# A change to a kernel

A Trainium2 kernel in Tile. Each change is traced through the code before it is run; then its result is given, and at the end why.

## The inputs

From the reference program:

~~~python
kernel_name = 'mk_adaln_d1_jaxref_r8_f4a0f6'
~~~

The reference program's inputs, by name, type and shape:

~~~text
L0_attn_x: float32 [2, 1024, 256]
L0_attn_Wq: float32 [256, 2048]
L0_attn_bq: float32 [2048]
L0_attn_Wk: float32 [256, 2048]
L0_attn_bk: float32 [2048]
L0_attn_Wv: float32 [256, 2048]
L0_attn_bv: float32 [2048]
L0_attn_Wo: float32 [2048, 256]
L0_attn_bo: float32 [256]
L0_ffn_wq_gate: int32 [704, 256]
L0_ffn_s_gate: float32 [704]
L0_ffn_wq_up: int32 [704, 256]
L0_ffn_s_up: float32 [704]
L0_ffn_wq_down: int32 [256, 704]
L0_ffn_s_down: float32 [256]
L0_c: float32 [2, 256]
L0_wmod: float32 [256, 1536]
~~~

## The kernel

This version passes the check below.

~~~python
from contextlib import ExitStack
import numpy as np
import concourse.bass as bass
import concourse.tile as tile
from concourse import mybir
from concourse.bass import ts
from concourse.masks import make_identity
from concourse._compat import with_exitstack
F32 = mybir.dt.float32
I32 = mybir.dt.int32
AF = mybir.ActivationFunctionType
ALU = mybir.AluOpType
PSUM = bass.MemoryType.PSUM
P = 128
B, S, D = 2, 1024, 256
H, DH = 16, 128
HID = 704
NT = S // P
KC = D // P
HG = 2
NG = H // HG
NF = (HID + P - 1) // P
FULL = (HID // P) * P
QB = 512
NB = S // QB
EPS = 1e-5
ZERO_POINT = 128.0
SCALE = DH ** -0.5
MASKED = -1e37
FLT_MAX = float(np.finfo(np.float32).max)
@with_exitstack
def adaln_block(ctx: ExitStack, tc: tile.TileContext, a, cos_d, sin_d, out):
    nc = tc.nc
    pool = lambda name, bufs, **k: ctx.enter_context(tc.tile_pool(name=name, bufs=bufs, **k))
    const = pool("const", 1)
    small = pool("small", 6)
    xnp = pool("xn", 4)
    fpool = pool("f", 2)
    rot = pool("rot", 2)
    ps_a = pool("ps_a", 2, space=PSUM)
    ps_o = pool("ps_o", 1, space=PSUM)
    ps_y = pool("ps_y", 1, space=PSUM)
    ps_sc = pool("ps_sc", 2, space=PSUM)
    x = [const.tile([P, NT, D], F32, name=f"x{b}") for b in range(B)]
    x_d = a["L0_attn_x"]
    R_BQ, R_BK, R_BV = 0, H, 2 * H
    cols = const.tile([P, 3 * H], F32, name="cols")
    sc = const.tile([P, B, KC], F32, name="sc")
    wmod = fpool.tile([P, 2, KC, 2 * D], F32, tag="f", name="wmod")
    wga = fpool.tile([P, KC, 2 * D], F32, tag="f", name="wga")
    def load_x(b, t, n, eng):
        eng.dma_start(x[b][:, t : t + n, :], x_d[b, :, t : t + n, :])
    nc.scalar.dma_start(sc, a["L0_c"])
    for n in range(KC):
        load_x(0, 2 * n, 2, nc.sync)
        half = slice(n * D, (n + 1) * D)
        nc.sync.dma_start(wmod[:, 0, :, half], a["L0_wmod"][0, :, :, half])
    nc.scalar.dma_start(cols, a["biases"])
    ident = const.tile([P, P], F32, name="ident")
    make_identity(nc, ident)
    ones = const.tile([P, P], F32, name="ones")
    nc.gpsimd.memset(ones, 1.0)
    warm_ps = ps_sc.tile([P, S], F32, tag="sc", name="warm_ps")
    for n in range(12):
        nc.tensor.matmul(warm_ps[:, :P], ones, ones, start=True, stop=True)
    warm = const.tile([P, 1], F32, name="warm")
    nc.scalar.activation(warm, ones[:, :1], AF.Silu)
    eps_t = const.tile([P, 1], F32, name="eps_t")
    nc.gpsimd.memset(eps_t, EPS)
    mask = const.tile([P, NT, P], F32, name="mask")
    nc.gpsimd.memset(mask, 0.0)
    nc.gpsimd.affine_select(
        out=mask[:, NT - 1, :],
        in_=mask[:, NT - 1, :],
        compare_op=ALU.is_ge,
        fill=MASKED,
        base=0,
        pattern=[[-1, P]],
        channel_multiplier=1,
    )
    modT = const.tile([P, 4, KC, B], F32, name="modT")
    gate = {
        (n, b): const.tile([P, D], F32, name=f"g{n}{b}") for n in ("a", "b") for b in range(B)
    }
    bo_bc = const.tile([P, D], F32, name="bo_bc")
    bvacc = const.tile([P, D], F32, name="bvacc")
    def modulation(which, pool, tag):
        pm = pool.tile([P, 512], F32, tag=tag, name=f"pm{which}")
        for n in range(2):
            for f in range(KC):
                at = (n * KC + f) * B
                for k in range(KC):
                    nc.tensor.matmul(
                        pm[:, at : at + B],
                        wmod[:, which // 2, k, n * D + f * P : n * D + (f + 1) * P],
                        sc[:, :, k],
                        start=(k == 0),
                        stop=(k == KC - 1),
                    )
        for n in range(2):
            nc.vector.tensor_scalar(
                modT[:, which + n].rearrange("p f b -> p (f b)"),
                pm[:, n * KC * B : (n + 1) * KC * B],
                float(n),
                None,
                ALU.add,
            )
    dram = pool("dram", 1, space=bass.MemoryType.DRAM)
    grow_d = dram.tile([B, 2 * D], F32, name="grow_d")
    def gates():
        pg = ps_a.tile([P, 512], F32, tag="a", name="pg")
        for k in range(KC):
            nc.tensor.matmul(pg[:B], sc[:, :, k], wga[:, k, :], start=(k == 0), stop=(k == KC - 1))
        sgn = rot.tile([P, QB], F32, tag="r1", name="sgn")[:B]
        nc.vector.tensor_scalar(sgn, pg[:B], 0.0, 2.0, ALU.is_ge, ALU.mult)
        mag = rot.tile([P, QB], F32, tag="r1", name="mag")[:B]
        nc.vector.tensor_scalar(mag, pg[:B], -1.0, None, ALU.mult)
        nc.vector.scalar_tensor_tensor(mag, pg[:B], 0.25, mag, ALU.max, ALU.max)
        nc.vector.scalar_tensor_tensor(mag, sgn, -1.0, mag, ALU.add, ALU.mult)
        nc.scalar.dma_start(grow_d, mag)
        for b in range(B):
            for m, n in enumerate(("a", "b")):
                nc.scalar.dma_start(
                    gate[n, b], grow_d[b : b + 1, m * D : (m + 1) * D].to_broadcast([P, D])
                )
    hpool = pool("hT", 1)
    wpool = pool("w", 2)
    vpool = pool("v", 2)
    qkpool = pool("qk", 2)
    ppool = pool("p", 3)
    ptpool = pool("pT", 1)
    opool = pool("attnT", 2)
    cos_t = hpool.tile([P, S], F32, tag="cs0", name="cos_t")
    sin_t = hpool.tile([P, S], F32, tag="cs1", name="sin_t")
    stats = {}
    def ln_stats(b, name, t):
        if t == 0:
            stats[b, name] = (
                small.tile([P, NT, 2], F32, tag="mv", name=f"mv_{name}{b}", bufs=2),
                small.tile([P, NT], F32, tag="rstd", name=f"rstd_{name}{b}", bufs=2),
            )
        st = small.tile([P, 6], F32, tag="st", name=f"st_{name}{b}_{t}")
        nc.vector.bn_stats(st, x[b][:, t, :])
        nc.vector.bn_aggr(stats[b, name][0][:, t, :], st)
    def ln_sqrt(b, name, t0, t1):
        mv, rstd = stats[b, name]
        nc.scalar.activation(rstd[:, t0:t1], mv[:, t0:t1, 1], AF.Sqrt, bias=eps_t)
    xns = {}
    def ln_scale(b, name, blk, part=range(4)):
        mv, rstd = stats[b, name]
        part = [4 * blk + j for j in part]
        some = slice(part[0], part[-1] + 1)
        nc.vector.reciprocal(rstd[:, some], rstd[:, some])
        for t in part:
            xn = xnp.tile([P, D], F32, tag="xn", name=f"xn_{name}{b}_{t}")
            nc.vector.tensor_scalar(
                xn, x[b][:, t, :], mv[:, t, 0:1], rstd[:, t : t + 1], ALU.subtract, ALU.mult
            )
            xns[b, name, t] = xn
    def ln_turn(b, name, blk, which, dest, split=False):
        for f in range(KC):
            pt = ps_a.tile([P, 512], F32, tag="a", name=f"ptx_{name}{b}_{blk}_{f}")
            for j in range(4):
                nc.tensor.transpose(
                    pt[:, ts(j, P)], xns[b, name, 4 * blk + j][:, ts(f, P)], ident
                )
            shift, scale = (modT[:, which + n, f, b : b + 1] for n in range(2))
            if split and f:
                nc.scalar.activation(dest[:, f, :], pt, AF.Identity, bias=shift, scale=scale)
            else:
                nc.vector.tensor_scalar(dest[:, f, :], pt, scale, shift, ALU.mult, ALU.add)
    wT = {
        n: const.tile([P, KC, w], F32, name=f"w{n}T")
        for n, w in (("gate", FULL), ("up", FULL), ("last", P))
    }
    wdT = [const.tile([P, NF, D], F32, name=f"wdT{b}") for b in range(B)]
    raws, sbc = {}, {}
    def ffn_scale_load():
        t = fpool.tile([P, 2 * HID], F32, tag="f", name="s_bc")
        nc.scalar.dma_start(t, a["scales"][:, : 2 * HID].to_broadcast([P, 2 * HID]))
        sbc.update(gate=t[:, :FULL], up=t[:, FULL : 2 * FULL], last=t[:, 2 * FULL :])
    def ffn_weight_load(n):
        if n == "gate":
            t = fpool.tile([P, KC * 2 * HID], I32, tag="f", name="raw")
            at = 0
            for m, w in (("gate", FULL), ("up", FULL), ("last", P)):
                raws[m] = t[:, at : at + KC * w].rearrange("p (k h) -> p k h", k=KC)
                at += KC * w
        nc.scalar.dma_start(raws[n], a[f"wq_{n}"])
    def ffn_weight_scale(n, k):
        nc.vector.scalar_tensor_tensor(
            wT[n][:, k, :], raws[n][:, k, :], -ZERO_POINT, sbc[n], ALU.add, ALU.mult
        )
    def ffn_down_load():
        raws["down"] = fpool.tile([P, NF, D], I32, tag="f", name="raw_down")
        nc.scalar.dma_start(raws["down"], a["wq_down"])
        sbc["down"] = xnp.tile([P, D], F32, tag="xn", name="s_down")
        nc.scalar.dma_start(sbc["down"], a["scales"][:, 2 * HID :].to_broadcast([P, D]))
    def ffn_down_scale(b, c):
        if c == 0:
            sd = sbc["down", b] = xnp.tile([P, D], F32, tag="xn", name=f"sd{b}")
            nc.vector.tensor_tensor(sd, sbc["down"], gate["b", b], ALU.mult)
        nc.vector.scalar_tensor_tensor(
            wdT[b][:, c : c + 2, :],
            raws["down"][:, c : c + 2, :],
            -ZERO_POINT,
            sbc["down", b].unsqueeze(1).to_broadcast([P, 2, D]),
            ALU.add,
            ALU.mult,
        )
    hT = {}
    def new_hT(b, blk):
        hT[b, blk] = hpool.tile([P, KC, QB], F32, tag=f"hT{blk}", name=f"hT{b}_{blk}")
        return hT[b, blk]
    def load_w(b, g, n):
        t = wpool.tile([P, KC, HG * DH], F32, tag=f"w{n}", name=f"w{n}_{b}{g}")
        nc.sync.dma_start(
            t, a[f"L0_attn_W{n}"][g]
        )
        weights[b, g][n] = t
    def load_proj(b, g):
        weights[b, g] = {}
        for n in ("q", "k", "v"):
            load_w(b, g, n)
    def load_out(b, g):
        t = wpool.tile([P, HG, D], F32, tag="wo", name=f"wo_{b}{g}")
        nc.sync.dma_start(
            t, a["L0_attn_Wo"][g]
        )
        if b == 0:
            for h in range(HG):
                c = R_BV + g * HG + h
                bw = small.tile([P, D], F32, tag="bw", name=f"bw_{g}{h}", bufs=2)
                nc.gpsimd.tensor_scalar(bw, t[:, h, :], cols[:, c : c + 1], None, ALU.mult)
                nc.gpsimd.tensor_tensor(bvacc, bvacc, bw, ALU.add)
        for h in range(HG):
            nc.gpsimd.tensor_tensor(t[:, h, :], t[:, h, :], gate["a", b], ALU.mult)
        weights[b, g]["o"] = t
    gbo = {}
    def bias_row():
        pb = ps_a.tile([P, 512], F32, tag="a", name="pbias")
        nc.tensor.matmul(pb[:, :D], ones, bvacc, start=True, stop=True)
        nc.vector.tensor_tensor(bo_bc, pb[:, :D], bo_bc, ALU.add)
        for b in range(B):
            gbo[b] = const.tile([P, D], F32, name=f"gbo{b}")
            nc.gpsimd.tensor_tensor(gbo[b], gate["a", b], bo_bc, ALU.mult)
    def add_bias(b, t):
        nc.gpsimd.tensor_tensor(x[b][:, t, :], x[b][:, t, :], gbo[b], ALU.add)
    vs, qks, outs, dens, rdens, probs, pTs = {}, {}, {}, {}, {}, {}, {}
    weights = {}
    def project_v(b, g, t):
        if t == 0:
            vs[b, g] = vpool.tile([P, NT, HG * DH], F32, tag="v", name=f"v_{b}{g}")
        pv = ps_a.tile([P, 512], F32, tag="a", name=f"pv_{b}{g}{t}")
        for j in range(2):
            n, r = divmod(t + j, QB // P)
            for k in range(KC):
                nc.tensor.matmul(
                    pv[:, ts(j, HG * DH)],
                    hT[b, n][:, k, ts(r, P)],
                    weights[b, g]["v"][:, k, :],
                    start=(k == 0),
                    stop=(k == KC - 1),
                )
        nc.scalar.copy(vs[b, g][:, t : t + 2, :].rearrange("p t d -> p (t d)"), pv)
    def project_qk(u, s, n):
        b, g, h = u
        head = g * HG + h
        if n == 0:
            qks[u, s] = qkpool.tile([P, S], F32, tag=f"{s}T", name=f"{s}T_{b}{g}{h}")
        dst = qks[u, s]
        pq = ps_a.tile([P, 512], F32, tag="a", name=f"p{s}_{b}{g}{h}{n}")
        for k in range(KC):
            nc.tensor.matmul(
                pq,
                weights[b, g][s][:, k, ts(h, DH)],
                hT[b, n][:, k, :],
                start=(k == 0),
                stop=(k == KC - 1),
            )
        c = (R_BQ if s == "q" else R_BK) + head
        sl, half = ts(n, QB), DH // 2
        r1 = rot.tile([P, QB], F32, tag="r1", name=f"r1_{s}{b}{g}{h}{n}")
        for to, of in ((slice(0, half), slice(half, DH)), (slice(half, DH), slice(0, half))):
            nc.scalar.activation(r1[to], pq[of], AF.Identity, bias=cols[of, c : c + 1])
        nc.gpsimd.tensor_tensor(r1, r1, sin_t[:, sl], ALU.mult)
        def rest():
            nc.vector.scalar_tensor_tensor(
                dst[:, sl], pq, cols[:, c : c + 1], cos_t[:, sl], ALU.add, ALU.mult
            )
            nc.gpsimd.tensor_tensor(dst[:, sl], dst[:, sl], r1, ALU.add)
        held.append(rest)
    held = []
    def release():
        for rest in held:
            rest()
        held.clear()
    def score(u, i):
        b, g, h = u
        tag = f"{b}{g}{h}{i}"
        qT, kT = qks[u, "q"], qks[u, "k"]
        L = (i + 1) * P
        if i == 0:
            dens[u] = small.tile([P, NT], F32, tag="den", name=f"den_{tag}", bufs=3)
            rdens[u] = small.tile([P, NT], F32, tag="rden", name=f"rden_{tag}", bufs=3)
        ps = ps_sc.tile([P, S], F32, tag="sc", name=f"ps_{tag}")
        for c in range(0, L, 512):
            e = min(L, c + 512)
            nc.tensor.matmul(ps[:, c:e], qT[:, ts(i, P)], kT[:, c:e], start=True, stop=True)
        nmax = small.tile([P, 1], F32, tag="nmax", name=f"nmax_{tag}")
        nc.vector.tensor_tensor_reduce(
            ps[:, :L],
            ps[:, :L],
            mask[:, NT - 1 - i :, :].rearrange("p t k -> p (t k)"),
            -SCALE,
            FLT_MAX,
            ALU.add,
            ALU.min,
            nmax,
        )
        return ps, nmax
    def expo(u, i, ps, nmax):
        b, g, h = u
        tag = f"{b}{g}{h}{i}"
        L = (i + 1) * P
        p = ppool.tile([P, S], F32, tag="p", name=f"p_{tag}")
        nc.scalar.activation(
            p[:, :L], ps[:, :L], AF.Exp, bias=nmax, scale=-1.0, accum_out=dens[u][:, i : i + 1]
        )
        probs[u, i] = p
    t32 = [const.tile([P, 4, 4, 4 * (j + 1), 32], F32, name=f"t32_{j}") for j in range(NB)]
    def turned(u, i):
        b, g, h = u
        blk, j = divmod(i, 4)
        p = probs.pop((u, i))
        nc.vector.transpose(
            t32[blk][:, :, j, : i + 1, :].rearrange("p c k b -> p k c b"),
            p[:, : (i + 1) * P].rearrange("p (k c a) -> p k c a", c=4, a=32),
        )
        if j < 3:
            return
        pT = ptpool.tile(
            [P, 4, 4, 4 * (blk + 1), 32], F32, tag=f"pT{blk}", name=f"pT_{b}{g}{h}{blk}"
        )
        pTs[u, blk] = pT
        for c in range(4):
            for r in range(4):
                nc.sync.dma_start(pT[ts(c, 32), r], t32[blk][ts(r, 32), c])
    pos = {}
    def values(u, blk, k0, k1):
        b, g, h = u
        if blk == 0 and k0 == 0:
            outs[u] = opool.tile([P, S], F32, tag="o", name=f"o_{b}{g}{h}")
        if k0 == 0:
            pos[u, blk] = ps_o.tile([P, 512], F32, tag="o", name=f"po_{b}{g}{h}{blk}")
        po = pos[u, blk]
        last = 4 * blk + 3
        pT = pTs[u, blk].rearrange("p r i k b -> p i r k b")
        for k in range(k0, k1):
            off = max(0, k - 4 * blk)
            nc.tensor.matmul(
                po[:, off * P :],
                vs[b, g][:, k, ts(h, DH)],
                pT[:, off:, :, k, :],
                start=(k == 0),
                stop=(k == last),
            )
        if k1 == last + 1:
            nc.scalar.copy(outs[u][:, ts(blk, QB)], po)
    banks = [(ps_y, "y"), (ps_o, "o"), (ps_a, "a"), (ps_a, "a")]
    turn = [0]
    def bank(name):
        pool, tag = banks[turn[0] % 4]
        turn[0] += 1
        return pool.tile([P, 512], F32, tag=tag, name=name)
    def project_out(u, t, late=False):
        b, g, h = u
        if t % 4 == 0:
            nc.vector.reciprocal(rdens[u][:, t : t + 4], dens[u][:, t : t + 4])
        name = f"py_{b}{g}{h}{t}"
        py = bank(name) if late else ps_y.tile([P, 512], F32, tag="y", name=name)
        nc.tensor.matmul(
            py[:, :D], outs[u][:, ts(t, P)], weights[b, g]["o"][:, h, :], start=True, stop=True
        )
        nc.vector.scalar_tensor_tensor(
            x[b][:, t, :], py[:, :D], rdens[u][:, t : t + 1], x[b][:, t, :], ALU.mult, ALU.add
        )
    h2s, gTs = {}, {}
    def new_h2(b, blk):
        tag = (f"hT{blk}", f"cs{blk}")[b]
        h2s[b, blk] = hpool.tile([P, KC, QB], F32, tag=tag, name=f"h2_{b}{blk}")
        return h2s[b, blk]
    def hidden(b, blk, c, late=True):
        if c == 0:
            gTs[b, blk] = fpool.tile([P, NF, QB], F32, tag="f", name=f"gT_{b}{blk}")
        last = c == NF - 1
        if late:
            pg = ps_sc.tile([P, S], F32, tag="sc", name=f"pgu_{b}{blk}{c}")
            pgs = [pg[:, ts(j, QB)] for j in range(2)]
        else:
            pgs = [
                ps_a.tile([P, 512], F32, tag="a", name=f"pgu_{b}{blk}{c}{j}") for j in range(2 - last)
            ]
        for pg, n in zip(pgs, ("gate",) if last else ("gate", "up")):
            for k in range(KC):
                nc.tensor.matmul(
                    pg,
                    wT["last"][:, k, :] if last else wT[n][:, k, ts(c, P)],
                    h2s[b, blk][:, k, :],
                    start=(k == 0),
                    stop=(k == KC - 1),
                )
        sg = ppool.tile([P, QB], F32, tag="p", name=f"sg_{b}{blk}{c}")
        if last:
            m = HID - FULL
            nc.scalar.activation(sg[m:], pgs[0][:m], AF.Silu)
            nc.vector.tensor_tensor(gTs[b, blk][:m, c, :], sg[m:], pgs[0][m:], ALU.mult)
        else:
            nc.scalar.activation(sg, pgs[0], AF.Silu)
            nc.vector.tensor_tensor(gTs[b, blk][:, c, :], sg, pgs[1], ALU.mult)
    def down(b, blk, j):
        t = blk * 4 + j
        pd = bank(f"pd_{b}{t}")
        for c in range(NF):
            m = min(P, HID - c * P)
            nc.tensor.matmul(
                pd[:, :D],
                gTs[b, blk][:m, c, ts(j, P)],
                wdT[b][:m, c, :],
                start=(c == 0),
                stop=(c == NF - 1),
            )
        yo = rot.tile([P, D], F32, tag="r1", name=f"yo_{b}{t}")
        nc.vector.tensor_tensor(yo, pd[:, :D], x[b][:, t, :], ALU.add)
        nc.sync.dma_start(out[b, ts(t, P), :], yo)
    units = [(b, g, h) for b in range(B) for g in range(NG) for h in range(HG)]
    N = len(units)
    def extras(n, i):
        if n == 0 and i == 2:
            gates()
        if n == 0 and i == 4:
            load_out(0, 0)
        if n == 0 and i == 6:
            modulation(2, ps_a, "a")
        if n == 2 and i == 7:
            ffn_scale_load()
        for m, name in ((3, "gate"), (5, "up"), (6, "last")):
            if n == m and i == 7:
                ffn_weight_load(name)
            if n == m + 1 and i in (2, 5):
                ffn_weight_scale(name, i // 4)
        if n in (4, 8) and i == 7:
            for t in range(4):
                load_x(1, n - 4 + t, 1, nc.scalar)
        if n == 10 and i == 7:
            ffn_down_load()
        if n in (11, 12) and i in (1, 3, 5):
            ffn_down_scale(n - 11, i - 1)
        if n == 13:
            ln_stats(1, "a", i)
        if n == 14 and i == 1:
            ln_sqrt(1, "a", 0, NT)
        for m, b, name in ((14, 1, "a"), (30, 0, "b")):
            if n == m and 2 <= i < 6:
                ln_scale(b, name, 0, (i - 2,))
            if n == m and i in (6, 7):
                if i == 6:
                    dest = new_hT(1, 0) if b else new_h2(0, 0)
                    ln_turn(b, name, 0, 0 if b else 2, dest)
                ln_scale(b, name, 1, ((0, 1), (2, 3))[i - 6])
            if n == m + 1 and i == 0:
                dest = new_hT(1, 1) if b else new_h2(0, 1)
                ln_turn(b, name, 1, 0 if b else 2, dest)
        if n == 14 and i == 5:
            bias_row()
        if n == 15:
            add_bias(0, i)
        if n == 20:
            add_bias(1, i)
        if n == 28:
            ln_stats(0, "b", i)
        if n == 29 and i == 1:
            ln_sqrt(0, "b", 0, NT)
    with tc.manual_schedule():
        nc.scalar.activation(
            sc.rearrange("p b k -> p (b k)"), sc.rearrange("p b k -> p (b k)"), AF.Silu
        )
        nc.scalar.activation(warm, eps_t, AF.Sqrt)
        weights[0, 0] = {}
        load_w(0, 0, "q")
        load_w(0, 0, "k")
        for t, t_d in ((cos_t, cos_d), (sin_t, sin_d)):
            nc.sync.dma_start(t[:, :QB], t_d[:, :QB])
        load_w(0, 0, "v")
        for t in (4, 6):
            load_x(0, t, 2, nc.sync)
        for t, t_d in ((cos_t, cos_d), (sin_t, sin_d)):
            nc.sync.dma_start(t[:, QB:], t_d[:, QB:])
        nc.sync.dma_start(wga, a["w_gates"])
        nc.sync.dma_start(wmod[:, 1], a["L0_wmod"][1])
        load_proj(*units[2][:2])
        nc.gpsimd.memset(bvacc, 0.0)
        for blk, t in enumerate(t32):
            for j in range(3):
                nc.gpsimd.memset(t[:, :, j, 4 * blk + j + 1 :, :], 0.0)
        for t in (0, 2):
            for j in range(2):
                ln_stats(0, "a", t + j)
            ln_sqrt(0, "a", t, t + 2)
            if t:
                ln_scale(0, "a", 0, (0, 1))
        modulation(0, ps_y, "y")
        ln_scale(0, "a", 0, (2, 3))
        ln_turn(0, "a", 0, 0, new_hT(0, 0), split=True)
        for s in ("q", "k"):
            project_qk(units[0], s, 0)
        for t in range(4, NT):
            ln_stats(0, "a", t)
        ln_sqrt(0, "a", 4, NT)
        for t in (0, 2):
            project_v(0, 0, t)
        held.pop(0)()
        ln_scale(0, "a", 1)
        held.pop(0)()
        ln_turn(0, "a", 1, 0, new_hT(0, 1), split=True)
        for s in ("q", "k"):
            project_qk(units[0], s, 1)
        nc.gpsimd.dma_start(bo_bc, a["L0_attn_bo"].to_broadcast([P, D]))
        for n, u in enumerate(units):
            b, g, h = u
            prev = units[n - 1] if n else None
            nxt = units[n + 1] if n + 1 < N else None
            nb, ng = (b, g + 1) if g + 1 < NG else (b + 1, 0)
            more = nb < B
            for i in range(NT):
                ps, nmax = score(u, i)
                if i >= 1:
                    turned(u, i - 1)
                elif prev:
                    turned(prev, NT - 1)
                expo(u, i, ps, nmax)
                if i < 4 and n > 1:
                    project_out(units[n - 2], 4 + i)
                if i >= 4 and prev:
                    project_out(prev, i - 4)
                release()
                if i in (1, 3, 4, 6) and nxt:
                    project_qk(nxt, *{1: ("q", 0), 3: ("k", 0), 4: ("q", 1), 6: ("k", 1)}[i])
                if i in (5, 6) and prev:
                    values(prev, 1, 4 * (i - 5), 4 * (i - 4))
                if i == 7 and prev:
                    values(u, 0, 0, 4)
                if n == 1 and i == 1:
                    values(prev, 0, 0, 4)
                if i in (0, 2):
                    if h == 0:
                        project_v(b, g, 4 + i)
                    elif more:
                        project_v(nb, ng, i)
                if not nxt and 1 <= i < 7:
                    hidden(0, 0, i - 1, late=False)
                extras(n, i)
                if i == 7 and h == 1:
                    if more:
                        load_out(nb, ng)
                    if n + 3 < N:
                        load_proj(*units[n + 3][:2])
        u, prev = units[-1], units[-2]
        turned(u, 7)
        for c in range(4):
            hidden(0, 1, c)
            project_out(prev, 4 + c, late=True)
            project_out(u, c, late=True)
        values(u, 1, 0, 8)
        hidden(0, 1, 4)
        for t in range(4, NT):
            project_out(u, t, late=True)
        hidden(0, 1, 5)
        for t in range(NT):
            ln_stats(1, "b", t)
        ln_sqrt(1, "b", 0, NT)
        down(0, 0, 0)
        ln_scale(1, "b", 0)
        down(0, 0, 1)
        down(0, 0, 2)
        ln_turn(1, "b", 0, 2, new_h2(1, 0))
        down(0, 0, 3)
        ln_scale(1, "b", 1)
        for c in range(NF):
            hidden(1, 0, c)
            if c == 0:
                ln_turn(1, "b", 1, 2, new_h2(1, 1))
            if c in (1, 2, 3, 4):
                down(0, 1, c - 1)
        for c in range(NF):
            hidden(1, 1, c)
            if c in (1, 2, 3, 4):
                down(1, 0, c - 1)
        for j in range(4):
            down(1, 1, j)
def _rotary_tables():
    f = np.float32
    inv = f(1.0) / f(10000.0) ** (np.arange(0, DH, 2, dtype=f) / f(DH))
    pos = np.outer(np.arange(S, dtype=f), inv).T
    cos, sin = np.cos(pos), np.sin(pos)
    return (
        np.ascontiguousarray(np.concatenate([cos, cos]).astype(f)),
        np.ascontiguousarray(np.concatenate([-sin, sin]).astype(f)),
    )
def kernel(**inputs):
    import concourse.bacc as bacc
    from concourse.bass_utils import run_bass_kernel_spmd
    nc = bacc.Bacc(
        "TRN2", target_bir_lowering=False, num_devices=1, dynamic_dma_scratch_size=4096
    )
    arrays, args = {}, {}
    def given(name, v):
        v = np.ascontiguousarray(v)
        arrays[name] = v
        return nc.dram_tensor(name, v.shape, mybir.dt.from_np(v.dtype), kind="ExternalInput").ap()
    v = {n: np.asarray(w) for n, w in inputs.items()}
    def by_partition(w, lead=0):
        n = w.shape[:lead]
        return np.moveaxis(w.reshape(*n, -1, P, w.shape[-1]), lead, lead + 1)
    args["L0_attn_x"] = given("in_x", by_partition(v["L0_attn_x"], 1))
    for n in "qkv":
        w = np.moveaxis(v[f"L0_attn_W{n}"].reshape(D, NG, HG * DH), 1, 0)
        args[f"L0_attn_W{n}"] = given(f"in_W{n}", by_partition(w, 1))
    args["L0_attn_Wo"] = given("in_Wo", by_partition(v["L0_attn_Wo"].reshape(NG, HG * DH, D), 1))
    biases = np.stack([v[f"L0_attn_b{n}"] for n in "qkv"]).reshape(3 * H, DH)
    args["biases"] = given("in_biases", biases.T)
    args["L0_attn_bo"] = given("in_bo", v["L0_attn_bo"].reshape(1, D))
    args["L0_c"] = given("in_c", np.moveaxis(v["L0_c"].reshape(B, KC, P), 2, 0))
    wmod = v["L0_wmod"].reshape(D, 2, 3, D)
    args["L0_wmod"] = given(
        "in_wmod", by_partition(np.moveaxis(wmod[:, :, :2], 1, 0).reshape(2, D, 2 * D), 1)
    )
    args["w_gates"] = given("in_w_gates", by_partition(wmod[:, :, 2].reshape(D, 2 * D)))
    gate, up, down = (v[f"L0_ffn_wq_{n}"].T for n in ("gate", "up", "down"))
    args["wq_gate"] = given("in_wq_gate", by_partition(gate[:, :FULL]))
    args["wq_up"] = given("in_wq_up", by_partition(up[:, :FULL]))
    args["wq_last"] = given(
        "in_wq_last", by_partition(np.concatenate([gate[:, FULL:], up[:, FULL:]], axis=1))
    )
    args["wq_down"] = given("in_wq_down", by_partition(np.concatenate([down, down[FULL:]])))
    sg, su, sd = (v[f"L0_ffn_s_{n}"] for n in ("gate", "up", "down"))
    args["scales"] = given(
        "in_scales", np.concatenate([sg[:FULL], su[:FULL], sg[FULL:], su[FULL:], sd])[None]
    )
    cos, sin = _rotary_tables()
    cos_d, sin_d = given("rotary_cos", cos), given("rotary_sin", sin)
    out = nc.dram_tensor("out_0", (B, S, D), F32, kind="ExternalOutput").ap()
    with tile.TileContext(nc) as tc:
        adaln_block(tc, args, cos_d, sin_d, out)
    r = run_bass_kernel_spmd(nc, [arrays], core_ids=[0])
    return r.results[0]["out_0"]
~~~

## The check

Each version is built for the chip and then run in the instruction-level simulator with its race detector on. The run must end, and the outputs must be finite and agree with the reference within bounds. A version can fail by a data race, a semaphore race, a deadlock, NaN or inf, wrong values, a read of memory that it has not written, or a refusal by the build. The simulator fills memory that was never written with NaN and refuses most reads of bytes that still belong to an earlier tile. Tile gives a tile its slot at its first write; tiles of one tag take their slots in the order in which the code first writes them, while other ready work may be reordered; a deadlock over slots is found when the kernel is built.

## Change 1, to the kernel above

~~~diff
--- before.py
+++ after.py
@@ -61,8 +61,10 @@
     ones = const.tile([P, P], F32, name="ones")
     nc.gpsimd.memset(ones, 1.0)
     warm_ps = ps_sc.tile([P, S], F32, tag="sc", name="warm_ps")
-    for n in range(12):
-        nc.tensor.matmul(warm_ps[:, :P], ones, ones, start=True, stop=True)
+    def warm_up(count):
+        for n in range(count):
+            nc.tensor.matmul(warm_ps[:, :P], ones, ones, start=True, stop=True)
+    warm_up(9)
     warm = const.tile([P, 1], F32, name="warm")
     nc.scalar.activation(warm, ones[:, :1], AF.Silu)
     eps_t = const.tile([P, 1], F32, name="eps_t")
@@ -97,6 +99,10 @@
                         start=(k == 0),
                         stop=(k == KC - 1),
                     )
+        pms[which] = pm
+    pms = {}
+    def shift_scale(which):
+        pm = pms[which]
         for n in range(2):
             nc.vector.tensor_scalar(
                 modT[:, which + n].rearrange("p f b -> p (f b)"),
@@ -117,10 +123,10 @@
         nc.vector.tensor_scalar(mag, pg[:B], -1.0, None, ALU.mult)
         nc.vector.scalar_tensor_tensor(mag, pg[:B], 0.25, mag, ALU.max, ALU.max)
         nc.vector.scalar_tensor_tensor(mag, sgn, -1.0, mag, ALU.add, ALU.mult)
-        nc.scalar.dma_start(grow_d, mag)
+        nc.sync.dma_start(grow_d, mag)
         for b in range(B):
             for m, n in enumerate(("a", "b")):
-                nc.scalar.dma_start(
+                nc.sync.dma_start(
                     gate[n, b], grow_d[b : b + 1, m * D : (m + 1) * D].to_broadcast([P, D])
                 )
     hpool = pool("hT", 1)
@@ -436,12 +442,11 @@
     units = [(b, g, h) for b in range(B) for g in range(NG) for h in range(HG)]
     N = len(units)
     def extras(n, i):
-        if n == 0 and i == 2:
-            gates()
         if n == 0 and i == 4:
             load_out(0, 0)
         if n == 0 and i == 6:
             modulation(2, ps_a, "a")
+            shift_scale(2)
         if n == 2 and i == 7:
             ffn_scale_load()
         for m, name in ((3, "gate"), (5, "up"), (6, "last")):
@@ -510,16 +515,20 @@
             if t:
                 ln_scale(0, "a", 0, (0, 1))
         modulation(0, ps_y, "y")
+        warm_up(3)
         ln_scale(0, "a", 0, (2, 3))
+        shift_scale(0)
         ln_turn(0, "a", 0, 0, new_hT(0, 0), split=True)
+        warm_up(5)
         for s in ("q", "k"):
             project_qk(units[0], s, 0)
         for t in range(4, NT):
             ln_stats(0, "a", t)
         ln_sqrt(0, "a", 4, NT)
+        held.pop(0)()
+        gates()
         for t in (0, 2):
             project_v(0, 0, t)
-        held.pop(0)()
         ln_scale(0, "a", 1)
         held.pop(0)()
         ln_turn(0, "a", 1, 0, new_hT(0, 1), split=True)
~~~

### Trace

1. The hunks in order.
 - Warm-up: the 12 matmuls on `warm_ps` (pool `ps_sc`, tag "sc", 2 slots of [P, 1024] fp32, so two banks each) become `warm_up(count)`. It is called with 9 here, then with 3 and 5 inside `tc.manual_schedule()`.
 - `modulation` is cut in two. The matmuls store `pm` in `pms[which]`, and `shift_scale(which)` does the two vector adds into `modT`.
 - `gates()`: the write of `grow_d` and the four broadcast reads move from the scalar queue to the sync queue.
 - `extras`: the `gates()` call at n=0, i=2 goes, and `shift_scale(2)` follows `modulation(2, ps_a, "a")`.
 - Prologue: `warm_up(3)`, `shift_scale(0)` after `ln_scale(0, "a", 0, (2, 3))`, and `warm_up(5)` are added. The first `held.pop(0)()` moves above the `project_v` loop, and `gates()` follows it. This touches tags "a" (`ps_a`, 2 slots) and "r1" (`rot`, 2 slots).

2. Warm-up. Does a late `warm_up` write a slot that another tile already holds? `warm_ps` is first written by the 9 matmuls and last by the 5 before `project_qk`. The next "sc" tile is `ps_{tag}` in `score(units[0], 0)`, much later in the code. It can take the second slot, and `score(u, 1)` gets the first once the last warm-up is done. All the writers are TensorE, and nothing reads `warm_ps`. Each matmul has `start=True` and writes 128 columns in one bank, and no other accumulation group is open in that bank. Closed.

3. `modulation` and `shift_scale`. Is `pms` bound when it is used? `pms = {}` runs while the function body is built, before any call. `modulation(0, ps_y, "y")` sets `pms[0]` before `shift_scale(0)`, and `pms[2]` is set directly before `shift_scale(2)`. `pm` for 0 holds the single "y" slot until the moved adds. The next "y" tile is the `py` of `project_out(prev, 0)` at n=1, i=4. `shift_scale(0)` precedes `ln_turn(0, "a", 0, 0, ...)`, the first reader of `modT[:, 0]` and `modT[:, 1]`. In between, `ln_scale` touches only `rstd`, `mv`, `x` and `xn`. Closed by that call order.

4. DMA queue. `nc.sync.dma_start(grow_d, mag)` is a plain fp32 copy, legal on the SP queue. The reads of `grow_d` depend on the write, and the Trainium skill's "DMA: Bandwidth & Descriptors" says one queue does not order two such transfers, so a completion wait is required. `grow_d` is a tile of a pool, so that dependency is tracked. `wga` was loaded by `nc.sync.dma_start(wga, a["w_gates"])` earlier in the prologue. The first reader of a gate is `load_out(0, 0)` at n=0, i=4, still after `gates()`. No bytes are read unwritten here.

5. Tag "a" at the new site. `project_qk(units[0], "q", 0)` writes `pq_q`, and the "k" call writes `pq_k`; both slots are taken. `pg` in `gates()` is third. It needs the slot of `pq_q`, whose readers are the two activations into `r1` and the `scalar_tensor_tensor` in `rest` for q. The moved `held.pop(0)()` emits that `rest` before `gates()`. So `pg` gets its slot.
 `pv` for t=0 then needs the slot of `pg` or that of `pq_k`, the latter read last by the second `rest`, which is later in the code. Does that stall for ever? The wait is on TensorE, and the second `rest` is on VectorE and GpSimd, so by itself it is harmless as long as VectorE reaches that `rest`. The earlier order had the same shape: both `pv` tiles waited on VectorE work written after them. What matters is VectorE's progress.

6. Tag "r1" at the new site. First writes, in code order: `r1_q` (slot 0, ScalarE), `r1_k` (slot 1, ScalarE), `sgn`, `mag`, both of the last two on VectorE.
 - `r1_q`: its last reader is `nc.gpsimd.tensor_tensor(dst[:, sl], dst[:, sl], r1, ALU.add)` in the q `rest`, emitted by the first pop. Slot 0 frees.
 - `sgn`: `nc.vector.tensor_scalar(sgn, pg[:B], 0.0, 2.0, ...)` takes slot 0.
 - `mag`: `nc.vector.tensor_scalar(mag, pg[:B], -1.0, None, ALU.mult)` needs a second slot.
 Could slot 0 serve again? No. `sgn` is read by the last `scalar_tensor_tensor(mag, sgn, -1.0, mag, ...)`, which comes after the first write of `mag`. So `mag` needs slot 1, that is, the release of `r1_k`.

7. Who releases `r1_k`? The k `rest` is still in `held` when `gates()` runs, since only one pop has happened. It is emitted by the second `held.pop(0)()`, after `gates()`, two `project_v` calls and `ln_scale(0, "a", 1)`. Its body is a VectorE `scalar_tensor_tensor` into `dst[:, sl]`, then the GpSimd add that reads `r1`. The GpSimd add needs the VectorE result in `dst`. VectorE order as written is: q `rest`, `sgn`, `mag` (three instructions), `ln_scale` reciprocal and four scales, then k `rest`.
 So the first write of `mag` waits for the GpSimd add. That add waits for the k `scalar_tensor_tensor`, which stands behind `mag` on the same engine. The cycle is closed: VectorE `mag` → slot 1 → GpSimd add → VectorE k `rest` → VectorE `mag`.

8. Could the k `rest` be moved ahead of `mag`? Its inputs (`pq_k`, `cols`, `cos_t`) are ready, so a scheduler free to reorder one engine's work could take it first. This region is under `with tc.manual_schedule():`, whose name and use point to the written order being kept on each engine. The Trainium skill's PSUM page calls the VectorE queue strict FIFO, so the engine itself will not overtake. The semantics of `manual_schedule` are not printed, which leaves some room.

9. Was the former place free of this? At n=0, i=2 the loop calls `release()` before `extras(n, i)`. `project_qk` is called at i=1 and not again until i=3, so `held` is empty when `gates()` runs. Both "r1" tiles then had all readers already emitted, and `sgn` and `mag` could take both slots. This differs from the new site by exactly one pending `rest`.

10. The remaining places. `pv` for t=2 takes its slot of tag "a" after `pv` for t=0, behind the VectorE reads of `pg` in `gates()` or the second `rest`, which are part of the blocked sequence; it adds nothing new. The `xn` tiles of `ln_scale(0, "a", 1)` reuse the four slots read by the transposes of the first `ln_turn`, emitted before. The sync queue would sit behind `grow_d` waiting on `mag`, a consequence and not a cause.

11. Weighing. No race, value or read fault was found in the warm-up, the `pms` split or the queue change. The one fault is the slot cycle on tag "r1": three tiles (`r1_k`, `sgn`, `mag`) must live at once in two slots, with the release of `r1_k` behind `mag` on VectorE. With engine order kept as written it holds on every timing, and it would be found while the kernel is built. The forecast is a deadlock, with the meaning of `manual_schedule` as the remaining doubt.

Verdict before the run: it deadlocks (chance of passing: 9 in 100).

### Result

The version deadlocked.

~~~text
DeadlockException: Deadlock detected!
Tile pv_000_295 (needed by I-296, InstMatmult from kernel.py::264) is waiting for a slot of tag 'a' of pool 'ps_a' (bufs=2); all of that tag's slots are held by pg_280, pk_0000_258.
Tile mag_285 (needed by I-286, InstTensorScalarPtr from kernel.py::123) is waiting for a slot of tag 'r1' of pool 'rot' (bufs=2); all of that tag's slots are held by r1_k0000_261, sgn_283.
If the tiles on a line above must be live at the same time, raise bufs= for their tag or give some of them another tag.
  line 662, in kernel: with tile.TileContext(nc) as tc:
~~~

## Trying a fix

Step 7 found it. In the message, `mag_285` waits on tag `r1` while `sgn_283` and `r1_k0000_261` hold both slots; the pending k `rest` must release the latter. `pv_000_295` waits on tag `a`, where that same `rest` is the last reader of `pk_0000_258`.

~~~diff
--- before.py
+++ after.py
@@ -527,9 +527,9 @@
         ln_sqrt(0, "a", 4, NT)
         held.pop(0)()
+        held.pop(0)()
         gates()
         for t in (0, 2):
             project_v(0, 0, t)
         ln_scale(0, "a", 1)
-        held.pop(0)()
         ln_turn(0, "a", 1, 0, new_hT(0, 1), split=True)
         for s in ("q", "k"):
~~~

Both `rest` calls now precede `gates()`, so `sgn` and `mag` can take the slots of `r1_q` and `r1_k`, and `pv` that of `pk`. The k `rest` needs only `pq`, `cols`, `cos_t` and GpSimd work already written. The next `r1` tiles wait for `sgn` and for the sync DMA of `mag`, which sits behind plain loads only. A second hidden fault looks unlikely. Chance of passing: 93 in 100.

The patched version passed the check.

The pass confirms that emitting the k `rest` before `gates()` ends both waits: that one moved call is all that the patch changes. The patched version was not run on a chip. The patch cures the fault and keeps every hunk's aim. It gives up the place of `ln_scale(0, "a", 1)` ahead of the k `rest`, and `mag` now follows that `rest`. Calling `gates()` after the second pop, in its old place, is another place to mend, untested.

## Why change 1 failed

The rule is from the check's text: a tile gets its slot at its first write, and tiles of one tag are first written in code order. A slot is free only once the uses of its earlier tile are done. A cycle closes when such a use, or work that it depends on, stands behind the waiting instruction on one engine. Here the last use of `r1_k` is a GpSimd add, and it depends on the VectorE `scalar_tensor_tensor` of the k `rest`, which stood behind `mag`. That the written order holds inside `tc.manual_schedule()` is not printed. The two runs bear it out here, since the patch moved only the k `rest` and the deadlock went. Before the change, `release()` emptied `held` before `gates()`.

On a chip. The build stops while the instructions are being ordered, so no program exists and nothing reaches a chip.

The trace in hindsight. Steps 6 and 7 decided it, and they hold. Step 5 rightly made the `pv` wait depend on VectorE's progress. Step 8 left open whether `manual_schedule` keeps the written order; that rested on its name and on a hardware queue fact, and the result supports it, since no reordering rescued the build. Steps 2 to 4 found nothing, and the patched version keeps those edits and passes.

To carry over. When a block that takes tiles from a shared tag is moved between a producer and its deferred consumer (here a closure in `held`), count the tiles of that tag still live at the new place, and check that neither the use that frees the slot nor any work it depends on, on whatever engine, has to wait behind the block's own waiting instruction.
